# A change to a kernel

A Trainium2 kernel in raw Bass. Each change is traced through the code before it is run; then its result is given, and at the end why.

## The inputs

From the reference program:

~~~python
kernel_name = 'mk_vit_tower_d2_tok_img768_r4_bea04e'
~~~

The reference program's inputs, by name, type and shape:

~~~text
x: float32 [32, 96, 96, 3]
L0_tok_gamma: float32 [3840]
L0_tok_beta: float32 [3840]
L0_tok_W: float32 [3840, 192]
L0_tok_b: float32 [192]
L0_attn_Wq: float32 [192, 192]
L0_attn_bq: float32 [192]
L0_attn_Wk: float32 [192, 192]
L0_attn_bk: float32 [192]
L0_attn_Wv: float32 [192, 192]
L0_attn_bv: float32 [192]
L0_ffn_gate_w: float32 [16, 192]
L0_ffn_shared_wg: float32 [2, 192, 768]
L0_ffn_shared_wu: float32 [2, 192, 768]
L0_ffn_shared_wd: float32 [2, 768, 192]
L0_ffn_wg: float32 [16, 192, 768]
L0_ffn_wu: float32 [16, 192, 768]
L0_ffn_wd: float32 [16, 768, 192]
L1_attn_w_q: float32 [192, 768]
L1_attn_w_k: float32 [192, 768]
L1_attn_w_v: float32 [192, 768]
L1_attn_w_o: float32 [768, 192]
L1_attn_b_o: float32 [192]
L1_ffn_router_w: float32 [8, 192]
L1_ffn_Wg: float32 [8, 768, 192]
L1_ffn_Wu: float32 [8, 768, 192]
L1_ffn_Wd: float32 [8, 192, 768]
~~~

## The kernel

This version passes the check below. Parts that the changes do not touch are left out, as marked.

~~~python
import numpy as np
import concourse.bass as bass
from concourse import mybir
from concourse.alu_op_type import AluOpType as ALU
ACT = mybir.ActivationFunctionType
AX = mybir.AxisListType
F32 = mybir.dt.float32
BF16 = mybir.dt.bfloat16
F16 = mybir.dt.float16
U32 = mybir.dt.uint32
BATCH, IMG, CH, PATCH, D = 32, 96, 3, 16, 192
SIDE = IMG // PATCH
# ... lines 13 to 16 left out
G = PER * SEQ
NT = -(-BATCH // PER)
PAD_TOKENS = NT * G
LAST = TOKENS - (NT - 1) * G
KD = 96
TAP_CHUNKS = 8
HEADS = 12
HD = (16, 64)
INNER = (HEADS * HD[0], HEADS * HD[1])
HIDDEN = 768
HC = HIDDEN // 128
EXPERTS = (16, 8)
BT = 96
BLOCK = 2 * BT
# ... lines 31 to 33 left out
MASKED = -(2.0 ** 100)
X_SCALE, W_SCALE = 16.0, 64.0
XW = 1 / (X_SCALE * W_SCALE)
QKV_SCALE = 16.0
P_SCALE = 4096.0
def tap_table():
# ... lines 40 to 46 left out
    rows, counts = [], []
    for n, taps in sorted(classes.items()):
        taps = taps + [None] * (-len(taps) % TAP_CHUNKS)
        for i in range(0, len(taps), TAP_CHUNKS):
            rows.append(taps[i:i + TAP_CHUNKS])
            counts.append(n)
    return rows, counts
TAPS, TAP_COUNTS = tap_table()
TP = len(TAPS)
C_IDENT = 0
# ... lines 57 to 60 left out
C_THRESH = C_IOTA_B + max(BLOCKS)
N_THRESH = -(-TOKENS // BLOCK)
C_PIDX = C_THRESH + N_THRESH
# ... lines 64 to 70 stand in the diff
    c[:, C_IDENT:C_IDENT + 128] = np.eye(128)
    c[:, C_UPPER:C_UPPER + G] = p[:, None] < np.arange(G)[None, :]
    c[:, C_ONES:C_ONES + 128] = 1
    c[:, C_IOTA_E:C_IOTA_E + max(EXPERTS)] = np.arange(max(EXPERTS))
    c[:, C_IOTA_B:C_IOTA_B + max(BLOCKS)] = np.arange(max(BLOCKS))
    c[:, C_THRESH:C_THRESH + N_THRESH] = BLOCK * np.arange(N_THRESH)
    c[:, C_PIDX] = p
    c[LAST:, C_INVALID + NT - 1] = 100
# ... lines 79 to 85 stand in the diff
    def sb(name, shape, dt=F32):
        return nc.alloc_sbuf_tensor(name, shape, dt)
    def sem(name):
# ... lines 89 to 91 left out
    ps = nc.alloc_psum_tensor("ps", [128, 8, 512], F32)
    cst = sb("cst", [128, C_ALL])
    h = sb("h", [G, NT, D])
# ... lines 95 to 101 stand in the diff
    rstd = sb("rstd", [G, NT])
    var = sb("var", [G, NT])
    rinv = sb("rinv", [G, NT])
    ident = cst[:, C_IDENT:C_IDENT + 128]
    ones = cst[:, C_ONES:C_ONES + 128]
    big = sb("big", [128, TAP_CHUNKS * 5 * D])
    w5_sb = big[:TP, :].rearrange("p (c g n) -> p c g n", c=TAP_CHUNKS, g=5)
# ... lines 109 to 121 left out
    ah, al = sb("ah", [128, 2, W_COLS[1]], F16), sb("al", [128, 2, W_COLS[1]], F16)
# ... lines 123 to 127 left out
    qkh = work[:, 0:o_qkl].bitcast(F16).rearrange("p (q n) -> p q n", q=4)
    qkl = work[:, o_qkl:o_prob].bitcast(F16).rearrange("p (q n) -> p q n", q=4)
    prob = work[:G, o_prob:o_pth].rearrange("p (n t) -> p n t", n=HEADS)
    pth = work[:G, o_pth:o_ptl].bitcast(F16).rearrange("p (n t) -> p n t", n=HEADS)
    ptl = work[:G, o_ptl:o_ctx].bitcast(F16).rearrange("p (n t) -> p n t", n=HEADS)
# ... lines 133 to 138 stand in the diff
    rs = sb("rs", [G, HEADS])
    graw = [sb(f"graw{l}", [KD, 2, EXPERTS[l]]) for l in range(2)]
    gh = [sb(f"gh{l}", [KD, 2, EXPERTS[l]], F16) for l in range(2)]
    gl = [sb(f"gl{l}", [KD, 2, EXPERTS[l]], F16) for l in range(2)]
    wraw = sb("wraw", [KD, 4, HIDDEN])
    half = 4 * HIDDEN // 2
    wah = [shared[:KD, s * half:(s + 1) * half].bitcast(F16).rearrange("p (q n) -> p q n", q=4) for s in range(2)]
    wal = [shared[:KD, (2 + s) * half:(3 + s) * half].bitcast(F16).rearrange("p (q n) -> p q n", q=4)
# ... lines 147 to 172 left out
    xgh, xgl = sb("xgh", [KD, 2, 2, BLOCK], F16), sb("xgl", [KD, 2, 2, BLOCK], F16)
# ... lines 174 to 176 left out
    hsh = big[:, 0:HC * 4 * G].rearrange("p (m t) -> p m t", m=HC)
    yg = big[:G, 0:2 * NT * D].rearrange("p (k t n) -> p k t n", k=2, t=NT)
# ... lines 179 to 185 left out
    s_const_set, s_zfill, s_setup, s_weff = sem("s_const_set"), sem("s_zfill"), sem("s_setup"), sem("s_weff")
    s_const_ps, s_crow, s_crep, s_cs = sem("s_const_ps"), sem("s_crow"), sem("s_crep"), sem("s_cs")
# ... lines 188 to 193 left out
    A = [{n: sem(f"a{l}_{n}") for n in a_names + (("ctp", "cte", "op") if l else ())} for l in range(2)]
    m_names = ("lgp", "oh", "cnt", "ex", "exr", "idx", "scat", "comb", "ydone")
    M = [{n: sem(f"m{l}_{n}") for n in m_names + (() if l else ("gup", "silu", "mul", "dnp", "dne"))}
         for l in range(2)]
    b_names = ("tp", "teh", "te", "wh", "wl", "gu", "sl", "hm", "dn", "ye")
    B = [{n: sem(f"b{l}_{n}") for n in b_names} for l in range(2)]
    w_in = [sems(f"b{l}_w", 4) for l in range(2)]
    xg_in, wd_in, y_out, g_y = ([sems(f"b{l}_{n}", 2) for l in range(2)] for n in ("xg", "wd", "yo", "gy"))
# ... lines 202 to 224 left out
    def wait_from(eng, s, value):
        if not isinstance(value, int) or value > 0:
            eng.wait_ge(s, value)
# ... lines 228 to 231 left out
    with block:
        @block.sync
        def _(sp):
# ... lines 235 to 238 left out
            sp.dma_start(cst[:, :], const).then_inc(s_const, 16)
# ... lines 240 to 259 left out
            for l in range(2):
# ... lines 261 to 276 left out
                def step(n, s, k, more):
# ... lines 278 to 281 left out
                    if isinstance(n, int) and n == 0:
# ... lines 283 to 286 left out
                    if not isinstance(n, int) or n >= 1:
                        load_down(n - 1, 1 - s)
                    if not isinstance(n, int) or n >= 3:
                        store_y(n - 3, 1 - s)
                over_blocks(pairs, step)(sp)
# ... lines 292 to 297 left out
            for t in range(NT):
                rows = G if t < NT - 1 else LAST
                sp.wait_ge(M[1]["comb"], t + 1)
                sp.dma_start(out[t * G:t * G + rows, :], h[:rows, t, :]).then_inc(s_out, 16)
            sp.wait_ge(s_out, 16 * NT)
        @block.gpsimd
        def _(pool):
            constants = [(zero[:, :], 0.0), (xh[KD:, :, :], 0.0), (xh[KD:KD + 1, 1, :], X_SCALE), (xl[KD:, :, :], 0.0)]
            for l in range(2):
                constants += [(vh[l][:, :, HD[l]:], QKV_SCALE), (vl[l][:, :, HD[l]:], 0.0)]
            for n, (to, value) in enumerate(constants):
                nc.gpsimd.memset(to, value).then_inc(s_const_set, 1)
                pool.wait_ge(s_const_set, n + 1)
            pool.wait_ge(t_in[1], 16)
            pool.dma_start(araw[0], a0_w).then_inc(s_attw[0], 16)
            for l, src in ((0, gate0), (1, gate1)):
# ... lines 314 to 319 stand in the diff
                    pool.wait_ge(t_in[n % 2], 16 * (n // 2 + 1))
                pool.dma_start(slots_dram[lo:lo + 768, :].rearrange("(p r) n -> p (r n)", r=6), zero[:, :]
                               ).then_inc(s_zfill, 16)
            splits = 0
            def split(high, low, raw, done):
                nonlocal splits
                splits += 1
                nc.gpsimd.tensor_scalar(raw, raw, W_SCALE, None, ALU.mult).then_inc(s_high, 1)
                pool.wait_ge(s_high, 2 * splits - 1)
                nc.gpsimd.tensor_copy(high, raw).then_inc(s_high, 1)
                pool.wait_ge(s_high, 2 * splits)
                nc.gpsimd.tensor_tensor(low, raw, high, ALU.subtract).then_inc(done, 1)
# ... lines 332 to 346 left out
            for l in range(2):
# ... lines 348 to 351 left out
                for t in range(NT):
                    rows = G if t < NT - 1 else LAST
                    for k in range(2):
                        nc.gpsimd.indirect_dma_start(
                            out=slots_dram, out_offset=bass.IndirectOffsetOnAxis(ap=slot_i[:rows, k, t:t + 1], axis=0),
                            in_=xn[:rows, t, :], in_offset=None).then_inc(m["scat"], 16)
# ... lines 358 to 360 left out
                for t in range(NT):
                    for k in range(2):
                        if t:
                            pool.wait_ge(g_y[l][k], 16 * t)
                        nc.gpsimd.indirect_dma_start(
                            out=yg[:, k, t, :], out_offset=None, in_=slots_dram,
                            in_offset=bass.IndirectOffsetOnAxis(ap=slot_i[:, k, t:t + 1], axis=0)
                            ).then_inc(g_y[l][k], 16)
        @block.tensor
        def _(pe):
            pe.wait_ge(s_beta, 16)
            n = 0
            for c in range(TAP_CHUNKS):
                if c % 2 == 0:
                    pe.wait_ge(s_w5[c // 2], 16)
                for g in range(5):
                    mm = nc.tensor.matmul(ps[:1, 5, 0:D], b5_sb[:, c, g:g + 1], w5_sb[:, c, g, :],
                                          start=n == 0, stop=n == 5 * TAP_CHUNKS - 1)
                    n += 1
            mm.then_inc(s_const_ps, 1)
            pe.wait_ge(s_const, 16)
            pe.wait_ge(s_weff, 1)
            def tile(t, s, k):
                pe.wait_ge(t_in[s], 16 * (k + 1))
                pe.wait_ge(t_h[s], k)
                for c in range(TAP_CHUNKS):
                    nc.tensor.matmul(ps[:G, s, 0:D + 1], xc[:, s, c, :], weff[:, c, :],
                                     start=c == 0, stop=c == TAP_CHUNKS - 1)
                pe.wait_ge(t_red[s], k + 1)
                nc.tensor.matmul(ps[:G, s, D + 1:D + 2], xss[:, s, :], cst[:TP, C_COUNT:C_COUNT + 1],
                                 start=True, stop=True).then_inc(t_mm[s], 1)
# ... lines 392 to 399 left out
            def product(out, left, right, start, stop):
                for n, (a, b) in enumerate(((0, 0), (0, 1), (1, 0))):
                    mm = nc.tensor.matmul(out, left[a], right[b], start=start and n == 0, stop=stop and n == 2)
                return mm
            def turn(i):
                for t in range(NT):
# ... lines 406 to 408 left out
                    for c in range(2):
                        mm = nc.tensor.transpose(ps[:KD, t % 4, c * G:(c + 1) * G],
                                                 xn[:, t, c * KD:(c + 1) * KD], ident[:G, :G])
                    mm.then_inc(n_tp, 1)
# ... lines 413 to 422 stand in the diff
                    else:
                        pe.wait_ge(a["qkl"], sets * g + q - 1)
                    for j in range(3):
                        n = 3 * q + j
                        for c in range(2):
                            mm = product(ps[:, 4 + q % 2, j * G:(j + 1) * G],
                                         [w[:, c, n * 128:(n + 1) * 128] for w in (ah, al)],
                                         [x[:, c, bass.ds(g * G, G)] for x in (xh, xl)], c == 0, c == 1)
                    mm.then_inc(a["qkp"], 1)
                def project_v(g):
                    pe.wait_ge(a["qkl"], sets * (g + 1))
                    w, o = INNER[l] // (l + 1), 2 * 384 * (l + 1)
                    for b in range(l + 1):
                        for c in range(2):
                            mm = product(ps[:G, 4 + b, 0:w], [x[:, c, bass.ds(g * G, G)] for x in (xh, xl)],
# ... lines 438 to 482 stand in the diff
                    if not isinstance(g, int) or g < NT - 1:
                        pe.wait_ge(a["ve"], g + 2)
                    for j in range(6):
                        mm = nc.tensor.transpose(ps[:, 4 + j // 3, (j % 3) * G:(j % 3 + 1) * G],
                                                 ctx[:, j * 128:(j + 1) * 128], ident[:G, :G])
                        if j % 3 == 2:
                            mm.then_inc(a["ctp"], 1)
                def project_out(g):
                    for j in range(6):
                        if j == 0:
                            pe.wait_ge(a["cte"], 2 * g + 2)
# ... lines 494 to 501 stand in the diff
                    if more:
                        for q in range(2):
                            if before:
                                pe.wait_ge(a["cte"], 2 * g - 1 + q)
# ... lines 506 to 521 stand in the diff
                body(0, True, True)
                with pe.Fori(1, NT - 1) as g:
                    body(g, True)
                body(NT - 1, False)
# ... lines 526 to 529 left out
            def experts(l):
                m, b = M[l], B[l]
                E = EXPERTS[l]
                pe.wait_ge(s_gate_split, 2)
                for t in range(NT):
                    for c in range(2):
                        mm = product(ps[:G, 0, t * E:(t + 1) * E],
                                     [x[:KD, c, t * G:(t + 1) * G] for x in (xh, xl)],
                                     (gh[l][:, c, :], gl[l][:, c, :]), c == 0, c == 1)
                mm.then_inc(m["lgp"], 1)
                pe.wait_ge(m["oh"], 1)
                nc.tensor.matmul(ps[:G, 4, 0:NT * E], cst[:G, C_UPPER:C_UPPER + G],
# ... lines 542 to 546 left out
                if l == 0:
# ... lines 548 to 550 left out
                    def down(e, gi):
                        nonlocal ny
                        pe.wait_ge(m["mul"], HC * (3 * e + gi + 1))
                        for j, t in enumerate(GROUPS[gi]):
                            if ny >= 4:
                                pe.wait_ge(m["dne"], ny - 3)
                            for q in range(HC):
                                mm = nc.tensor.matmul(ps[:G, 4 + ny % 4, 0:D], hsh[:, q, j * G:(j + 1) * G],
                                                      wd[:, e, q, :], start=q == 0, stop=q == HC - 1)
                            mm.then_inc(m["dnp"], 1)
                            ny += 1
                    for e in range(2):
                        for gi, tiles in enumerate(GROUPS):
                            lo, w = tiles[0] * G, len(tiles) * G
                            pe.wait_ge(s_shared_split, 4 * (e + 1))
                            for q in range(HC):
                                if n >= 2:
                                    pe.wait_ge(m["mul"], n - 1)
                                for u in range(2):
                                    for c in range(2):
                                        mm = product(ps[:, 2 * (n % 2) + u, 0:w],
                                                     [m_[:, 2 * c + u, q * 128:(q + 1) * 128] for m_ in (wah[e], wal[e])],
                                                     [x[:KD, c, lo:lo + w] for x in (xh, xl)], c == 0, c == 1)
                                mm.then_inc(m["gup"], 1)
# ... lines 575 to 577 left out
                def turn_x(n, s, k):
                    pe.wait_ge(xg_in[l][s], 16 * (k + 1))
                    wait_from(pe, b["te"], n - 1)
                    for c in range(2):
                        for j in range(2):
                            mm = nc.tensor.transpose(ps[:KD, 4 + s, c * BLOCK + j * BT:c * BLOCK + (j + 1) * BT],
                                                     xg[:, s, j, c * KD:(c + 1) * KD], ident[:BT, :BT])
                    mm.then_inc(b["tp"], 1)
                def gate_up(n, s, k):
                    pe.wait_ge(b["wl"], 4 * (n + 1))
                    pe.wait_ge(b["te"], n + 1)
                    for third in range(3):
                        pair = (s + third) % 2
                        wait_from(pe, b["hm"], 3 * n + third - 1)
                        for u in range(2):
                            for i in range(2):
                                q = 2 * third + i
                                for c in range(2):
                                    mm = product(ps[:, 2 * pair + u, i * BLOCK:(i + 1) * BLOCK],
                                                 [w[:, 2 * c + u, q * 128:(q + 1) * 128] for w in (wah[s], wal[s])],
                                                 (xgh[:, s, c, :], xgl[:, s, c, :]), c == 0, c == 1)
                        mm.then_inc(b["gu"], 1)
                def down_y(n, s, k):
# ... lines 601 to 603 left out
                    for j in range(2):
                        for q in range(HC):
                            mm = nc.tensor.matmul(ps[:BT, 6 + s, j * D:(j + 1) * D], hb[:, s, q, j * BT:(j + 1) * BT],
                                                  wd[:, s, q, :], start=q == 0, stop=q == HC - 1)
                    mm.then_inc(b["dn"], 1)
                def step(n, s, k, more):
# ... lines 610 to 624 left out
        def _(act):
# ... lines 626 to 646 left out
            def evacuate_turned(i):
                for t in range(NT):
                    act.wait_ge(n_tp, NT * i + t + 1)
                    nc.scalar.mul(xh[:KD, :, t * G:(t + 1) * G],
                                  ps[:KD, t % 4, 0:2 * G].rearrange("p (c t) -> p c t", c=2), X_SCALE
                                  ).then_inc(n_xh, 1)
            def split_piece(l, n, s, p, used):
                act.wait_ge(w_in[l][p], 16 * (n + 1))
                used()
                nc.scalar.mul(wah[s][:, p, :], wraw[:, p, :], W_SCALE).then_inc(B[l]["wh"], 1)
            def attention(l):
# ... lines 658 to 666 stand in the diff
                    w = HEADS // (l + 1)
                    for b in range(l + 1):
                        op = nc.scalar.mul(vh[l][:, b * w:(b + 1) * w, 0:HD[l]],
                                           ps[:G, 4 + b, 0:w * HD[l]].rearrange("p (h d) -> p h d", h=w),
                                           XW * QKV_SCALE)
                    op.then_inc(a["vh"], 1)
                def take_context(g):
                    for i in range(2):
# ... lines 675 to 706 stand in the diff
                body(0, True, True)
                with act.Fori(1, NT - 1) as g:
                    body(g, True)
# ... lines 710 to 712 left out
            def experts(l):
                m, b = M[l], B[l]
                E = EXPERTS[l]
# ... lines 716 to 718 left out
                if l == 0:
                    n = 0
                    for e in range(2):
                        for tiles in GROUPS:
                            w = len(tiles) * G
                            for q in range(HC):
                                act.wait_ge(m["gup"], n + 1)
                                if n >= 2:
                                    act.wait_ge(m["mul"], n - 1)
                                nc.scalar.activation(silu[:, n % 2, 0:w], ps[:, 2 * (n % 2), 0:w], ACT.Silu,
                                                     scale=XW
# ... lines 730 to 733 left out
                def free(n):
                    if isinstance(n, int) and n < 2:
# ... lines 736 to 739 left out
                def take_x(n, s):
                    act.wait_ge(b["tp"], n + 1)
                    free(n)
                    nc.scalar.mul(xgh[:, s, :, :].rearrange("p c t -> p (c t)"), ps[:KD, 4 + s, 0:2 * BLOCK], X_SCALE
# ... lines 744 to 755 left out
                def step(n, s, k, more):
# ... lines 757 to 763 left out
                    if not isinstance(n, int) or n >= 1:
# ... lines 765 to 768 left out
                over_blocks(pairs, step)(act)
# ... lines 770 to 778 left out
        def _(dve):
            count = [0]
            def link(op, before=None):
                op.then_inc(dve_own, 1)
                if before is None:
                    count[0] += 1
                    dve.wait_ge(dve_own, count[0])
                else:
                    dve.wait_ge(dve_own, before + 1)
            dve.wait_ge(s_gamma, 16)
            for c in range(0, TAP_CHUNKS, 2):
                dve.wait_ge(s_w5[c // 2], 16)
                dve.wait_ge(s_fold, c + 2)
                for g in range(1, 5):
                    for cc in (c, c + 1):
                        op = nc.vector.scalar_tensor_tensor(out=weff[:, cc, 0:D], in0=w5_sb[:, cc, g, :],
                                                            scalar=g5_sb[:, cc, g:g + 1], in1=weff[:, cc, 0:D],
                                                            op0=ALU.mult, op1=ALU.add)
                    link(op)
            dve.wait_ge(s_const, 16)
            nc.vector.tensor_copy(weff[:, :, D:D + 1],
# ... lines 800 to 806 stand in the diff
            def tile(t, s, k):
                dve.wait_ge(t_sq[s], k + 1)
                dve.wait_ge(t_mm[s], k)
                nc.vector.tensor_reduce(xss[:, s, :], xsq[:, s, :, :].rearrange("p c t -> p t c"), AX.X, ALU.add
                                        ).then_inc(t_red[s], 1)
            alternating(dve, 0, NT, tile)
            def inverse_root(n):
                link(nc.vector.reciprocal(rinv[:, :], var[:, :]))
                dve.sem_inc(s_var, 1)
                dve.wait_ge(s_root, n)
                link(nc.vector.tensor_tensor(rinv[:, :], rstd[:, :], rstd[:, :], ALU.mult))
                link(nc.vector.tensor_tensor(rinv[:, :], rinv[:, :], var[:, :], ALU.mult))
                link(nc.vector.tensor_scalar(rinv[:, :], rinv[:, :], -0.5, 1.5, ALU.mult, ALU.add))
                link(nc.vector.tensor_tensor(rstd[:, :], rstd[:, :], rinv[:, :], ALU.mult))
# ... lines 821 to 825 left out
            link(nc.vector.tensor_scalar(tst[:, :, :], tst[:, :, :], 1.0 / FEATURES, None, ALU.mult))
            link(nc.vector.tensor_tensor(var[:, :], tst[:, :, 0], tst[:, :, 0], ALU.mult))
            link(nc.vector.tensor_tensor(var[:, :], tst[:, :, 1], var[:, :], ALU.subtract))
            link(nc.vector.tensor_scalar(var[:, :], var[:, :], TOK_EPS, None, ALU.add))
            inverse_root(1)
            link(nc.vector.scalar_tensor_tensor(out=shift[:, :], in0=tst[:, :, 0], scalar=-1.0, in1=rstd[:, :],
                                                op0=ALU.mult, op1=ALU.mult))
            for t in range(NT):
                op = nc.vector.scalar_tensor_tensor(out=h[:, t, :], in0=h[:, t, :], scalar=rstd[:, t:t + 1],
                                                    in1=cs_sb[:, 1, :], op0=ALU.mult, op1=ALU.add)
            link(op)
            for t in range(NT):
                op = nc.vector.scalar_tensor_tensor(out=h[:, t, :], in0=cs_sb[:, 0, :], scalar=shift[:, t:t + 1],
                                                    in1=h[:, t, :], op0=ALU.mult, op1=ALU.add)
            link(op)
            def split_piece(l, n, s, p):
                dve.wait_ge(B[l]["wh"], 4 * n + p + 1)
                nc.vector.scalar_tensor_tensor(out=wal[s][:, p, :], in0=wraw[:, p, :], scalar=W_SCALE,
                                               in1=wah[s][:, p, :], op0=ALU.mult, op1=ALU.subtract
                                               ).then_inc(B[l]["wl"], 1)
            def normalise(i):
# ... lines 847 to 854 left out
                for t in range(NT):
                    nc.vector.tensor_scalar(xn[:, t, :], h[:, t, :], mv[:, t, 0:1], rstd[:, t:t + 1],
                                            ALU.subtract, ALU.mult).then_inc(n_xn, 1)
                for t in range(NT):
                    dve.wait_ge(n_xh, NT * i + t + 1)
                    nc.vector.scalar_tensor_tensor(
                        out=xl[:KD, :, t * G:(t + 1) * G],
                        in0=ps[:KD, t % 4, 0:2 * G].rearrange("p (c t) -> p c t", c=2), scalar=X_SCALE,
                        in1=xh[:KD, :, t * G:(t + 1) * G], op0=ALU.mult, op1=ALU.subtract).then_inc(n_xt, 1)
                if i == 2:
                    dve.wait_ge(s_wo, 32)
                    link(nc.vector.tensor_tensor(h[:, :, :], h[:, :, :],
                                                 bo[:, :].unsqueeze(1).to_broadcast([G, NT, D]), ALU.add))
# ... lines 868 to 879 stand in the diff
                    for b in range(l + 1):
                        op = nc.vector.scalar_tensor_tensor(
                            out=vl[l][:, b * w:(b + 1) * w, 0:hd],
                            in0=ps[:G, 4 + b, 0:w * hd].rearrange("p (h d) -> p h d", h=w),
# ... lines 884 to 890 stand in the diff
                def take_out(g):
                    dve.wait_ge(a["op"], g + 1)
# ... lines 893 to 925 stand in the diff
                                            ).then_inc(a["ctx"], 1)
                    if l == 0:
                        dve.wait_ge(a["ctx"], g + 1)
                        nc.vector.tensor_tensor(row(g), row(g), ctx[:, 0:D], ALU.add).then_inc(a["out"], 1)
                    if more:
                        take_v(g + 1)
                for q in range(sets):
                    take_qk(0, q)
# ... lines 934 to 940 left out
                count[0] = first_own + own_n * NT
                dve.wait_ge(a["out"], NT)
            def route(l):
                m, E, NB = M[l], EXPERTS[l], BLOCKS[l]
                iota_e = cst[:, C_IOTA_E:C_IOTA_E + E]
                dve.wait_ge(m["lgp"], 1)
                link(nc.vector.tensor_scalar(lg[:, :, 0:E], ps[:G, 0, 0:NT * E].rearrange("p (t e) -> p t e", e=E),
                                             XW, None, ALU.mult))
# ... lines 949 to 951 left out
                nc.vector.tensor_tensor(tmp[:, 0, :, 0:E], lg[:, :, 0:E],
                                        m8[:, :, 0:1].to_broadcast([G, NT, E]), ALU.subtract)
                nc.vector.tensor_tensor(pw[:, 1, :], m8[:, :, 1], m8[:, :, 0], ALU.subtract).then_inc(m["ex"], 1)
# ... lines 955 to 957 left out
                for k in range(2):
                    op = nc.vector.tensor_tensor(idxf[:, k, :], i8[:, :, k], cst[:G, C_INVALID:C_INVALID + NT], ALU.add)
                link(op)
                for k in range(2):
                    op = nc.vector.tensor_tensor(oh[:, k, :, 0:E], iota_e[:G, :].unsqueeze(1).to_broadcast([G, NT, E]),
                                                 idxf[:, k, :].unsqueeze(2).to_broadcast([G, NT, E]), ALU.is_equal)
# ... lines 964 to 1014 left out
            def experts(l):
                m, b = M[l], B[l]
                route(l)
                if l == 0:
                    n = ny = 0
                    for e in range(2):
                        for gi, tiles in enumerate(GROUPS):
                            w = len(tiles) * G
                            for q in range(HC):
# ... lines 1024 to 1027 left out
                                nc.vector.scalar_tensor_tensor(out=hsh[:, q, 0:w], in0=ps[:, 2 * (n % 2) + 1, 0:w],
                                                               scalar=XW, in1=silu[:, n % 2, 0:w], op0=ALU.mult,
                                                               op1=ALU.mult).then_inc(m["mul"], 1)
# ... lines 1031 to 1042 left out
                def take_x(n, s):
                    dve.wait_ge(b["teh"], n + 1)
                    nc.vector.scalar_tensor_tensor(out=xgl[:, s, :, :].rearrange("p c t -> p (c t)"),
                                                   in0=ps[:KD, 4 + s, 0:2 * BLOCK], scalar=X_SCALE,
                                                   in1=xgh[:, s, :, :].rearrange("p c t -> p (c t)"),
                                                   op0=ALU.mult, op1=ALU.subtract).then_inc(b["te"], 1)
                def multiply(n, s, third):
# ... lines 1050 to 1052 left out
                    nc.vector.scalar_tensor_tensor(
                        out=hb[:, s, 2 * third:2 * third + 2, :].rearrange("p q t -> p (q t)"),
                        in0=ps[:, 2 * pair + 1, 0:2 * BLOCK], scalar=XW, in1=silu[:, pair, 0:2 * BLOCK],
                        op0=ALU.mult, op1=ALU.mult).then_inc(b["hm"], 1)
                def step(n, s, k, more):
# ... lines 1058 to 1068 left out
                for t in range(NT):
                    for k in range(2):
# ... lines 1071 to 1075 left out
                        else:
                            op.then_inc(m["comb"], 1)
                dve.wait_ge(m["comb"], NT)
# ... lines 1079 to 1083 left out
def kernel(**inputs):
# ... lines 1085 to 1089 left out
    def parts(w):
# ... lines 1091 to 1094 left out
    for p, row in enumerate(TAPS):
# ... lines 1096 to 1108 left out
    for p, row in enumerate(TAPS):
# ... lines 1110 to 1153 left out
~~~

## The check

Each version is built for the chip and then run in the instruction-level simulator with its race detector on. The run must end, and the outputs must be finite and agree with the reference within bounds. A version can fail by a data race, a semaphore race, a deadlock, NaN or inf, wrong values, a read of memory that it has not written, or a refusal by the build. The simulator fills memory that was never written with NaN and refuses most reads of bytes that still belong to an earlier tile.

## Change 1, to the kernel above

~~~diff
--- before.py
+++ after.py
@@ -64,7 +64,7 @@
 C_INVALID = C_PIDX + 1
 C_COUNT = C_INVALID + NT
 C_MASK = C_COUNT + 1
-C_ALL = C_MASK + 3 * G
+C_ALL = C_MASK + 4 * G
 def shape_constants():
     c = np.zeros((128, C_ALL), np.float32)
     p = np.arange(128)
@@ -79,7 +79,7 @@
     c[:TP, C_COUNT] = TAP_COUNTS
     image = np.arange(G) // SEQ
     other = image[:, None] != image[None, :]
-    c[:G, C_MASK:] = np.tile(np.where(other, MASKED, 0.0), (1, 3))
+    c[:G, C_MASK:] = np.tile(np.where(other, MASKED, 0.0), (1, 4))
     return c
 def program(nc, const, xcol, w5, gamma5, beta5, tok_b, a0_w, a1_w, a1_wo, a1_bo, gate0, gate1,
             sh_wa, sh_wd, e0_wa, e0_wd, e1_wa, e1_wd, slots_dram, out):
@@ -95,7 +95,7 @@
     xn = sb("xn", [G, NT, D])
     xh, xl = sb("xh", [128, 2, PAD_TOKENS], F16), sb("xl", [128, 2, PAD_TOKENS], F16)
     identb = sb("identb", [G, G], BF16)
-    maskb = sb("maskb", [G, 3 * G], BF16)
+    maskb = sb("maskb", [G, 4 * G], BF16)
     zero = sb("zero", [128, 6 * D])
     st6 = sb("st6", [G, NT, 6])
     mv = sb("mv", [G, NT, 2])
@@ -133,6 +133,8 @@
     ctx = work[:G, o_ctx:o_ctxT]
     ctxT = work[:, o_ctxT:o_ctxT + 6 * G].rearrange("p (j t) -> p j t", j=6)
     araw = [work[:, 0:2 * w].rearrange("p (c n) -> p c n", c=2) for w in W_COLS]
+    kdh = big[:, 0:6 * G].bitcast(F16).rearrange("p (c h t) -> p c h t", c=3, h=4)
+    kdl = big[:, 6 * G:12 * G].bitcast(F16).rearrange("p (c h t) -> p c h t", c=3, h=4)
     vh = [sb(f"vh{l}", [G, HEADS, HD[l] + 1], F16) for l in range(2)]
     vl = [sb(f"vl{l}", [G, HEADS, HD[l] + 1], F16) for l in range(2)]
     mx = sb("mx", [G, HEADS])
@@ -314,6 +316,9 @@
                 pool.dma_start(graw[l][:, :, :], src).then_inc(s_gatew, 16)
             pool.dma_start(wo[:, :, :], a1_wo).then_inc(s_wo, 16)
             pool.dma_start(bo[:, :], a1_bo).then_inc(s_wo, 16)
+            pool.wait_ge(s_weff, 1)
+            pool.wait_ge(s_const_ps, 1)
+            nc.gpsimd.memset(big[:, 0:12 * G], 0.0).then_inc(s_const_set, 1)
             for lo in range(0, SLOTS, 6 * 128):
                 n = lo // 768 + 2
                 if n < NT:
@@ -413,10 +418,9 @@
                 pe.wait_ge(n_xt, NT * (i + 1))
             def attention(l):
                 a, hd, sets = A[l], HD[l], 2 * (l + 1)
-                per = 4 // (l + 1)
                 pe.wait_ge(s_att_split, l + 1)
                 pe.wait_ge(s_setup, 1)
-                pe.wait_ge(s_const_set, 8)
+                pe.wait_ge(s_const_set, 9)
                 def project_qk(g, q):
                     if q < 2:
                         wait_from(pe, a["ve"], g)
@@ -438,45 +442,47 @@
                                          [m[:, c, o + b * w:o + (b + 1) * w] for m in (ah, al)],
                                          c == 0, c == 1)
                     mm.then_inc(a["vp"], 1)
-                def scores(g, half):
-                    if half == 0:
+                def scores(g, i):
+                    if i == 0:
                         pe.wait_ge(a["qkl"], sets * (g + 1))
-                    wait_from(pe, a["ptl"], 2 * g - 1 + half if not isinstance(g, int) or g else 0)
-                    for b in (2 * half, 2 * half + 1):
-                        nc.tensor.matmul(ps[:G, b, 0:3 * G], identb[:, :], maskb[:, :], start=True, stop=False,
-                                         skip_group_check=True)
-                    for pos in range(3):
-                        for b in (2 * half, 2 * half + 1):
-                            head = 4 * pos + b
-                            chunk, r = head // per, (head % per) * (128 // per)
+                    wait_from(pe, a["ptl"], 3 * g - 2 + i if not isinstance(g, int) or g else 0)
+                    nc.tensor.matmul(ps[:G, i, 0:4 * G], identb[:, :], maskb[:, :], start=True, stop=False,
+                                     skip_group_check=True)
+                    for n, parts in enumerate(((0, 0), (0, 1), (1, 0))):
+                        x = (qkh, qkl)[parts[0]]
+                        if l == 0:
+                            y = (kdh, kdl)[parts[1]]
+                            mm = nc.tensor.matmul(ps[:G, i, 0:4 * G], x[:, 0, i * G:(i + 1) * G],
+                                                  y[:, i, :, :].rearrange("p h t -> p (h t)"),
+                                                  start=False, stop=n == 2, skip_group_check=True)
+                            continue
+                        y = (qkh, qkl)[parts[1]]
+                        for j in range(4):
+                            chunk, r = (4 * i + j) // 2, (j % 2) * hd
                             qs, js = chunk // 3, chunk % 3
-                            for i, (x, y) in enumerate(((qkh, qkh), (qkh, qkl), (qkl, qkh))):
-                                mm = nc.tensor.matmul(ps[:G, b, pos * G:(pos + 1) * G],
-                                                      x[r:r + hd, qs, js * G:(js + 1) * G],
-                                                      y[r:r + hd, sets // 2 + qs, js * G:(js + 1) * G],
-                                                      start=False, stop=pos == 2 and i == 2,
-                                                      skip_group_check=True)
+                            mm = nc.tensor.matmul(ps[:G, i, j * G:(j + 1) * G],
+                                                  x[r:r + hd, qs, js * G:(js + 1) * G],
+                                                  y[r:r + hd, 2 + qs, js * G:(js + 1) * G],
+                                                  start=False, stop=n == 2 and j == 3, skip_group_check=True)
                     mm.then_inc(a["score"], 1)
-                def turn_probs(g, half):
-                    pe.wait_ge(a["exp"], 2 * g + 1 + half)
-                    for n in range(6 * half, 6 * half + 6):
-                        b, pos = n // 3, n % 3
-                        mm = nc.tensor.transpose(ps[:G, b, pos * G:(pos + 1) * G], prob[:, n, :], ident[:G, :G])
+                def turn_probs(g, i):
+                    pe.wait_ge(a["exp"], 3 * g + 1 + i)
+                    for j in range(4):
+                        mm = nc.tensor.transpose(ps[:G, i, j * G:(j + 1) * G], prob[:, 4 * i + j, :], ident[:G, :G])
                     mm.then_inc(a["ptp"], 1)
-                def mix(g, half):
-                    pe.wait_ge(a["ptl"], 2 * g + 1 + half)
-                    if half == 0:
+                def mix(g, i):
+                    pe.wait_ge(a["ptl"], 3 * g + 1 + i)
+                    if i == 0:
                         pe.wait_ge(a["ve"], g + 1)
                         wait_from(pe, a["ctx"], g)
                         if l == 1:
                             wait_from(pe, a["out"], g)
                     per_bank = HEADS // (l + 1)
-                    for n in range(6 * half, 6 * half + 6):
-                        head = 4 * (n % 3) + n // 3
+                    for head in range(4 * i, 4 * i + 4):
                         o = (head % per_bank) * (hd + 1)
-                        mm = product(ps[:G, 6 + head // per_bank, o:o + hd + 1], (pth[:, n, :], ptl[:, n, :]),
+                        mm = product(ps[:G, 6 + head // per_bank, o:o + hd + 1], (pth[:, head, :], ptl[:, head, :]),
                                      (vh[l][:, head, :], vl[l][:, head, :]), True, True)
-                    if half:
+                    if i == 2:
                         mm.then_inc(a["pv"], 1)
                 def turn_context(g):
                     pe.wait_ge(a["ctx"], g + 1)
@@ -494,8 +500,8 @@
                         mm = nc.tensor.matmul(ps[:G, 6, 0:D], ctxT[:, j, :], wo[:, j, :], start=j == 0, stop=j == 5)
                     mm.then_inc(a["op"], 1)
                 def body(g, more, first=False):
-                    scores(g, 0)
-                    scores(g, 1)
+                    for i in range(3):
+                        scores(g, i)
                     before = l == 1 and not first
                     if before:
                         turn_context(g - 1)
@@ -506,16 +512,15 @@
                             project_qk(g + 1, q)
                     if before:
                         project_out(g - 1)
-                    turn_probs(g, 0)
-                    if more and l == 1:
-                        project_qk(g + 1, 2)
-                    turn_probs(g, 1)
-                    if more and l == 1:
-                        project_qk(g + 1, 3)
+                    for i in range(3):
+                        turn_probs(g, i)
+                        if more and l == 1 and i < 2:
+                            project_qk(g + 1, 2 + i)
                     mix(g, 0)
                     if more:
                         project_v(g + 1)
                     mix(g, 1)
+                    mix(g, 2)
                 for q in range(sets):
                     project_qk(0, q)
                 project_v(0)
@@ -658,9 +663,16 @@
                 a, sets = A[l], 2 * (l + 1)
                 def take_qk(g, q):
                     if q == 0:
-                        wait_from(act, a["score"], 2 * g)
+                        wait_from(act, a["score"], 3 * g)
                     act.wait_ge(a["qkp"], sets * g + q + 1)
-                    nc.scalar.mul(qkh[:, q, :], ps[:, 4 + q % 2, 0:3 * G], XW * QKV_SCALE).then_inc(a["qkh"], 1)
+                    if l == 0 and q == 1:
+                        for j in range(4):
+                            rows = slice(32 * j, 32 * j + 32)
+                            op = nc.scalar.mul(kdh[rows, :, j, :], ps[rows, 5, 0:3 * G].rearrange("p (c t) -> p c t", c=3),
+                                               XW * QKV_SCALE)
+                    else:
+                        op = nc.scalar.mul(qkh[:, q, :], ps[:, 4 + q % 2, 0:3 * G], XW * QKV_SCALE)
+                    op.then_inc(a["qkh"], 1)
                 def take_v(g):
                     act.wait_ge(a["vp"], g + 1)
                     wait_from(act, a["pv"], g)
@@ -675,32 +687,32 @@
                         act.wait_ge(a["ctp"], 2 * g + 1 + i)
                         nc.scalar.copy(ctxT[:, 3 * i:3 * i + 3, :].rearrange("p j t -> p (j t)"),
                                        ps[:, 4 + i, 0:3 * G]).then_inc(a["cte"], 1)
-                def exponentials(g, half):
-                    act.wait_ge(a["sub"], 2 * g + 1 + half)
-                    part = prob[:, 6 * half:6 * half + 6, :]
+                def exponentials(g, i):
+                    act.wait_ge(a["sub"], 3 * g + 1 + i)
+                    part = prob[:, 4 * i:4 * i + 4, :]
                     nc.scalar.activation(part, part, ACT.Exp, scale=float(HD[l]) ** -0.5 / QKV_SCALE ** 2
                                          ).then_inc(a["exp"], 1)
                 def take_probs(g, i):
                     if i == 0:
                         wait_from(act, a["pv"], g)
-                    act.wait_ge(a["ptp"], 2 * g + 1 + i)
-                    nc.scalar.mul(pth[:, 6 * i:6 * i + 6, :].rearrange("p (b j) t -> p b (j t)", b=2),
-                                  ps[:G, 2 * i:2 * i + 2, 0:3 * G], P_SCALE).then_inc(a["pth"], 1)
+                    act.wait_ge(a["ptp"], 3 * g + 1 + i)
+                    nc.scalar.mul(pth[:, 4 * i:4 * i + 4, :].rearrange("p j t -> p (j t)"),
+                                  ps[:G, i, 0:4 * G], P_SCALE).then_inc(a["pth"], 1)
                 def body(g, more, first=False):
                     if l == 1 and not first:
                         take_context(g - 1)
-                    for half in range(2):
-                        exponentials(g, half)
-                        if more:
-                            take_qk(g + 1, half)
-                    for half in range(2):
-                        take_probs(g, half)
-                        if more and l == 1:
-                            take_qk(g + 1, 2 + half)
+                    for i in range(3):
+                        exponentials(g, i)
+                        if more and i < 2:
+                            take_qk(g + 1, i)
+                    for i in range(3):
+                        take_probs(g, i)
+                        if more and l == 1 and i < 2:
+                            take_qk(g + 1, 2 + i)
                     if more:
                         take_v(g + 1)
                 act.wait_ge(s_setup, 1)
-                act.wait_ge(s_const_set, 8)
+                act.wait_ge(s_const_set, 9)
                 for q in range(sets):
                     take_qk(0, q)
                 take_v(0)
@@ -800,7 +812,7 @@
                                   cst[:TP, C_COUNT:C_COUNT + 1].unsqueeze(2).to_broadcast([TP, TAP_CHUNKS, 1])
                                   ).then_inc(s_weff, 1)
             nc.vector.tensor_copy(identb[:, :], cst[:G, C_IDENT:C_IDENT + G])
-            nc.vector.tensor_copy(maskb[:, :], cst[:G, C_MASK:C_MASK + 3 * G]).then_inc(s_setup, 1)
+            nc.vector.tensor_copy(maskb[:, :], cst[:G, C_MASK:C_MASK + 4 * G]).then_inc(s_setup, 1)
             dve.wait_ge(s_const_ps, 1)
             dve.wait_ge(s_tokb, 16)
             nc.vector.tensor_tensor(crow[:, :], ps[:1, 5, 0:D], tokb_sb[:, :], ALU.add).then_inc(s_crow, 1)
@@ -868,12 +880,20 @@
             def attention(l):
                 a, hd, sets = A[l], HD[l], 2 * (l + 1)
                 dve.wait_ge(s_setup, 1)
-                dve.wait_ge(s_const_set, 8)
+                dve.wait_ge(s_const_set, 9)
                 def take_qk(g, q):
                     dve.wait_ge(a["qkh"], sets * g + q + 1)
-                    nc.vector.scalar_tensor_tensor(out=qkl[:, q, :], in0=ps[:, 4 + q % 2, 0:3 * G],
-                                                   scalar=XW * QKV_SCALE, in1=qkh[:, q, :], op0=ALU.mult,
-                                                   op1=ALU.subtract).then_inc(a["qkl"], 1)
+                    if l == 0 and q == 1:
+                        for j in range(4):
+                            rows = slice(32 * j, 32 * j + 32)
+                            op = nc.vector.scalar_tensor_tensor(
+                                out=kdl[rows, :, j, :], in0=ps[rows, 5, 0:3 * G].rearrange("p (c t) -> p c t", c=3),
+                                scalar=XW * QKV_SCALE, in1=kdh[rows, :, j, :], op0=ALU.mult, op1=ALU.subtract)
+                    else:
+                        op = nc.vector.scalar_tensor_tensor(out=qkl[:, q, :], in0=ps[:, 4 + q % 2, 0:3 * G],
+                                                            scalar=XW * QKV_SCALE, in1=qkh[:, q, :], op0=ALU.mult,
+                                                            op1=ALU.subtract)
+                    op.then_inc(a["qkl"], 1)
                 def take_v(g):
                     dve.wait_ge(a["vh"], g + 1)
                     w = HEADS // (l + 1)
@@ -884,7 +904,7 @@
                             scalar=XW * QKV_SCALE, in1=vh[l][:, b * w:(b + 1) * w, 0:hd], op0=ALU.mult,
                             op1=ALU.subtract)
                     op.then_inc(a["ve"], 1)
-                own_n = 3
+                own_n = 4
                 first_own = count[0]
                 def row(g):
                     return h[:, bass.ds(g, 1), :].rearrange("p a n -> p (a n)")
@@ -893,33 +913,32 @@
                     nc.vector.tensor_tensor(row(g), ps[:G, 6, 0:D], row(g), ALU.add).then_inc(a["out"], 1)
                 def body(g, more, first=False):
                     own = first_own + own_n * g
-                    for half in range(2):
-                        banks = slice(2 * half, 2 * half + 2)
-                        scores = ps[:G, banks, 0:3 * G].rearrange("p b (j t) -> p b j t", j=3)
-                        maxima = mx[:, 6 * half:6 * half + 6].rearrange("p (b j) -> p b j", b=2)
-                        dve.wait_ge(a["score"], 2 * g + 1 + half)
-                        link(nc.vector.tensor_reduce(maxima, scores, AX.X, ALU.max), own + half)
-                        nc.vector.tensor_tensor(
-                            prob[:, 6 * half:6 * half + 6, :].rearrange("p (b j) t -> p b j t", b=2), scores,
-                            maxima.unsqueeze(3).to_broadcast([G, 2, 3, G]), ALU.subtract).then_inc(a["sub"], 1)
-                        if more:
-                            take_qk(g + 1, half)
+                    for i in range(3):
+                        scores = ps[:G, i, 0:4 * G].rearrange("p (j t) -> p j t", j=4)
+                        maxima = mx[:, 4 * i:4 * i + 4]
+                        dve.wait_ge(a["score"], 3 * g + 1 + i)
+                        link(nc.vector.tensor_reduce(maxima, scores, AX.X, ALU.max), own + i)
+                        nc.vector.tensor_tensor(prob[:, 4 * i:4 * i + 4, :], scores,
+                                                maxima.unsqueeze(2).to_broadcast([G, 4, G]), ALU.subtract
+                                                ).then_inc(a["sub"], 1)
+                        if more and i < 2:
+                            take_qk(g + 1, i)
                     if l == 1 and not first:
                         take_out(g - 1)
-                    for i in range(2):
-                        dve.wait_ge(a["pth"], 2 * g + 1 + i)
+                    for i in range(3):
+                        dve.wait_ge(a["pth"], 3 * g + 1 + i)
                         nc.vector.scalar_tensor_tensor(
-                            out=ptl[:, 6 * i:6 * i + 6, :].rearrange("p (b j) t -> p b (j t)", b=2),
-                            in0=ps[:G, 2 * i:2 * i + 2, 0:3 * G], scalar=P_SCALE,
-                            in1=pth[:, 6 * i:6 * i + 6, :].rearrange("p (b j) t -> p b (j t)", b=2),
+                            out=ptl[:, 4 * i:4 * i + 4, :].rearrange("p j t -> p (j t)"),
+                            in0=ps[:G, i, 0:4 * G], scalar=P_SCALE,
+                            in1=pth[:, 4 * i:4 * i + 4, :].rearrange("p j t -> p (j t)"),
                             op0=ALU.mult, op1=ALU.subtract).then_inc(a["ptl"], 1)
-                        if more and l == 1:
+                        if more and l == 1 and i < 2:
                             take_qk(g + 1, 2 + i)
                     dve.wait_ge(a["pv"], g + 1)
                     nb = l + 1
                     got = ps[:G, 6:6 + nb, 0:HEADS // nb * (hd + 1)].rearrange("p b (h d) -> p b h d", d=hd + 1)
                     rv = rs[:, :].rearrange("p (b h) -> p b h", b=nb)
-                    link(nc.vector.reciprocal(rv, got[:, :, :, hd]), own + 2)
+                    link(nc.vector.reciprocal(rv, got[:, :, :, hd]), own + 3)
                     cv = ctx[:, 0:INNER[l]].rearrange("p (b h d) -> p b h d", b=nb, d=hd)
                     nc.vector.tensor_tensor(cv, got[:, :, :, 0:hd],
                                             rv.unsqueeze(3).to_broadcast([G, nb, HEADS // nb, hd]), ALU.mult
~~~

### Trace

1. Hunks in order.
- `C_ALL`, `c[:G, C_MASK:]`, `maskb`: mask widened from 3G to 4G columns.
- `kdh`, `kdl`: new fp16 views of `big[:, 0:12 * G]`, shape [128, 3, 4, G].
- Pool: waits on `s_weff` and `s_const_ps`, then a memset of `big[:, 0:12 * G]`, a ninth increment of `s_const_set`.
- PE, ACT, DVE attention: wait 8 becomes 9.
- PE `scores`: three groups of four heads in banks 0 to 2, instead of two halves over banks 0 to 3. Layer 0 uses a block-diagonal K; layer 1 uses 64-row slices.
- `turn_probs`, `mix`, `body`: three parts, natural head order.
- ACT and DVE `take_qk`: layer 0, q=1 goes to `kdh`/`kdl` in four 32-row pieces.
- Exponentials, `take_probs`, maxima, `ptl`: three trips, factors of 2 become 3; `own_n` 3 becomes 4.

2. Sizes. SIDE=6 gives 36 patches. PER and SEQ are in lines left out; PER=3, SEQ=36 fits, so G=108. Then 4G=432 fp32 is 1728 bytes, inside one 2 KiB bank. `kdh` takes 648 fp32 columns, or 1296 fp16 = 3*4*108; `kdl` takes the next 648. `big` has 8*5*192=7680 columns. `maskb` grows by G bf16 and `cst` by G fp32, together under 1 KiB per partition.

3. Does the memset destroy `w5_sb` too early? PE's last read carries `mm.then_inc(s_const_ps, 1)`. DVE's folds are followed by `link(op)`, and then the copy that increments `s_weff`. The group-0 fold is ahead of DVE through `dve.wait_ge(s_fold, c + 2)`. Both semaphores are waited on by Pool, so the printed readers are finished. The issuer of the fold is in lines left out; no printed Pool line before the memset does it.

4. Is the count of nine right? `constants` holds four entries plus two per layer: 8. The new memset makes 9, and PE, ACT and DVE all wait for 9 before attention. That orders the zeroing before ACT's first `kdh` write and DVE's first `kdl` write. The off-diagonal blocks are zero rather than unwritten.

5. Does another view overwrite these bytes during attention 0? `hsh` and `yg` overlap them. `hsh` is written by DVE in `experts(0)`, after `dve.wait_ge(a["out"], NT)`; each `out` follows `pv`, hence all scores. `shared` is declared in lines left out, but `wah` is live together with `hsh`, which already covers columns 0 to 2591.

6. Layer 0 arithmetic. Formerly head=4*pos+b used chunk head//4 and row 32*(head%4). Now group i is the chunk and j the row block. `kdh[rows, :, j, :]` puts the K of chunk c in block j, so contracting 128 rows gives head 4i+j. Rows 16 to 31 of each block now enter the sum; the host lines that pack those weight columns are left out. ACT and DVE slices start at 0, 32, 64, 96, and the DVE operation has one PSUM input, which is legal.

7. Score and probability counts. For g=0, `scores(0, i)` has no wait. For g=1 it waits for `ptl` at 1, 2, 3, each freeing exactly bank i. For g=10 it waits for 28, 29, 30, and 30 have been produced by the end of g=9. ACT's `take_qk(g+1, 0)` waits for `score` at 3(g+1), all groups of g, before overwriting `qkh` or `kdh`; DVE follows through `qkh`.

8. Layer 1 order in `body`: PE runs turn 0, project 2, turn 1, project 3, turn 2, mix 0, `project_v`, mix 1, mix 2. ACT alternates `take_probs` 0, `take_qk` 2, `take_probs` 1, `take_qk` 3, `take_probs` 2. DVE alternates likewise. `mix(g, 0)` needs `ptl` 3g+1, and `project_v` needs four `qkl` of g+1, all supplied before DVE waits for `pv`. No cycle appears. DVE has four links per trip: own+0, 1, 2, 3, matching `own_n = 4`.

9. Layer 1 scores: which array rows write which bank? `r = (j % 2) * hd` with hd=64 gives r = 0, 64, 0, 64 for j = 0 to 3. All four outputs go to `ps[:G, i, j * G:(j + 1) * G]`, the same bank i. So consecutive 64-row matmuls come from disjoint row tiles, (0..63) and (64..127), and write columns 0:108 and 108:216 of one bank, in the same partition quadrants.

10. Does queue order close that? The Trainium skill's TensorE page says matmuls in different row groups run concurrently, start to start about 4 ns apart, although they complete in order. Its PSUM page says different row tiles cannot access one PSUM bank at the same time, that software must synchronise them, and that two such writes into one bank × quadrant were measured to raise a collision at four or more columns. Here each has 108 columns.

11. Did anything removed guard it? Before, head=4*pos+b gave r=(b%2)*64 in layer 1 and r=32*b in layer 0. Each bank therefore received its slices from one row tile, and neighbouring matmuls alternated banks 2*half and 2*half+1. The new layer 0 spans all 128 rows and is safe. The new layer 1 drops the pairing: no wait or full-row matmul stands between j=0 and j=1. The mask matmul uses rows 0:108, overlapping both tiles, but it precedes only the first.

12. Remaining: `mix` keeps full-K products; `turn_probs` reads `prob[:, 4 * i + j, :]` after `exp` 3g+1+i, and writes bank i after `sub`. Both hold.

13. Ranking. The counts, aliases and shapes hold on the printed lines. The one rule found broken is in layer 1: row tiles 0 and 64 write the same PSUM bank back to back with nothing between them, on every group. The forecast is a PSUM bank conflict. The doubt is whether the simulator models overlap within TensorE's own queue; if it treats that queue as serial, the version should pass.

Verdict before the run: it fails with a data race (chance of passing: 46 in 100).

### Result

The version failed with a data race.

~~~text
PsumBankConflict: PSUM bank conflict (core 0): PE WRITE(ps) and the earlier PE WRITE(ps) both use PSUM bank 0, partitions 0-31, and nothing orders them: the earlier instruction is PE instruction #3462 and engine PE is only synchronized with PE instructions through #3448. PSUM collision: two Tensor Engine matmuls from different row tiles (stationary operands at SBUF partitions 0 and 64, tiling mode 64x128) write the same PSUM bank quadrant (partitions 0-107 and 0-107) without ordering. The PE array runs different row tiles of one tiling mode concurrently; on trn2 this is NRT error 1004 (PSUM_COLLISION) at 4 or more fp32 columns per matmul and silently wrong sums at 1-2 columns.
Prior Instruction I-3601 :  PE Matmult out=[dt.float32@ps_set:[[4096, 108], [1, 108]]] in=[dt.float16@work_set+648:[[10608, 64], [1, 108]], dt.float16@work_set:[[10608, 64], [1, 108]]] start_tensor_calc=False stop_tensor_calc=False tile_size=(64, 128) tile_position=(0, 0) 
Current Instruction I-3602 :  PE Matmult out=[dt.float32@ps_set+108:[[4096, 108], [1, 108]]] in=[dt.float16@work_set+679560:[[10608, 64], [1, 108]], dt.float16@work_set+678912:[[10608, 64], [1, 108]]] start_tensor_calc=False stop_tensor_calc=False tile_size=(64, 128) tile_position=(64, 0) 
~~~

## Trying a fix

Steps 9 to 11 found this fault. I-3601 is j=0 at tile_position (0, 0); I-3602 is j=1 at (64, 0), at ps_set+108 in bank 0. A repair must order the two row tiles within each layer 1 bank; four heads in three banks cannot separate six and six.

~~~diff
--- before.py
+++ after.py
@@ -194,5 +194,5 @@
     a_names = ("qkp", "qkh", "qkl", "vp", "vh", "ve", "score", "sub", "exp", "ptp", "pth", "ptl", "pv",
                "ctx", "out")
-    A = [{n: sem(f"a{l}_{n}") for n in a_names + (("ctp", "cte", "op") if l else ())} for l in range(2)]
+    A = [{n: sem(f"a{l}_{n}") for n in a_names + (("ctp", "cte", "op", "rowt") if l else ())} for l in range(2)]
     m_names = ("lgp", "oh", "cnt", "ex", "exr", "idx", "scat", "comb", "ydone")
     M = [{n: sem(f"m{l}_{n}") for n in m_names + (() if l else ("gup", "silu", "mul", "dnp", "dne"))}
@@ -449,20 +449,25 @@
                     nc.tensor.matmul(ps[:G, i, 0:4 * G], identb[:, :], maskb[:, :], start=True, stop=False,
                                      skip_group_check=True)
-                    for n, parts in enumerate(((0, 0), (0, 1), (1, 0))):
-                        x = (qkh, qkl)[parts[0]]
-                        if l == 0:
-                            y = (kdh, kdl)[parts[1]]
-                            mm = nc.tensor.matmul(ps[:G, i, 0:4 * G], x[:, 0, i * G:(i + 1) * G],
-                                                  y[:, i, :, :].rearrange("p h t -> p (h t)"),
-                                                  start=False, stop=n == 2, skip_group_check=True)
-                            continue
-                        y = (qkh, qkl)[parts[1]]
-                        for j in range(4):
-                            chunk, r = (4 * i + j) // 2, (j % 2) * hd
-                            qs, js = chunk // 3, chunk % 3
-                            mm = nc.tensor.matmul(ps[:G, i, j * G:(j + 1) * G],
-                                                  x[r:r + hd, qs, js * G:(js + 1) * G],
-                                                  y[r:r + hd, 2 + qs, js * G:(js + 1) * G],
-                                                  start=False, stop=n == 2 and j == 3, skip_group_check=True)
+                    for side in range(l + 1):
+                        if side == 1:
+                            pe.wait_ge(a["rowt"], 3 * g + 1 + i)
+                        for n, parts in enumerate(((0, 0), (0, 1), (1, 0))):
+                            x = (qkh, qkl)[parts[0]]
+                            if l == 0:
+                                y = (kdh, kdl)[parts[1]]
+                                mm = nc.tensor.matmul(ps[:G, i, 0:4 * G], x[:, 0, i * G:(i + 1) * G],
+                                                      y[:, i, :, :].rearrange("p h t -> p (h t)"),
+                                                      start=False, stop=n == 2, skip_group_check=True)
+                                continue
+                            y = (qkh, qkl)[parts[1]]
+                            for j in (side, side + 2):
+                                chunk, r = (4 * i + j) // 2, side * hd
+                                qs, js = chunk // 3, chunk % 3
+                                mm = nc.tensor.matmul(ps[:G, i, j * G:(j + 1) * G],
+                                                      x[r:r + hd, qs, js * G:(js + 1) * G],
+                                                      y[r:r + hd, 2 + qs, js * G:(js + 1) * G],
+                                                      start=False, stop=n == 2 and j == 3, skip_group_check=True)
+                        if l == 1 and side == 0:
+                            mm.then_inc(a["rowt"], 1)
                     mm.then_inc(a["score"], 1)
                 def turn_probs(g, i):
~~~

In layer 1 each bank receives the slices of rows 0 to 63, then a completion wait, then those of rows 64 to 127. The new count rises once per group, so 3 * g + 1 + i matches it, and the increment precedes its wait. Successive groups use different banks. Risks are one more semaphore, likely affordable, and a wrong value or a layer 1 ordering fault that the early stop hid. Chance of passing: 87 in 100.

The patched version passed the check.

The run confirms that the wait on `rowt` orders the two row tiles in each bank, and that the counts, the added semaphore (a guess at left-out lines when handed in) and layer 1 values pass; the patched version was not run on a chip. The patch cures the fault and keeps the three-part scheme. Ordering is not the only repair, as the text before the patch has it: a zero-padded K that contracts all 128 rows, as in layer 0, would leave no row tiles to order. It gives up the overlap of the 64-row tiles within a group. The printed lines show no other place to mend.

## Why change 1 failed

The deciding rule is on the Trainium skill's PSUM page: two TensorE writes from different row tiles of one tiling mode must not meet in one bank and quadrant without ordering, and software has to supply that order.

Before the change, `head = 4 * pos + b` tied the start row to the bank alone, so the unordered slice matmuls of a bank shared one row tile.

A chip would be harmed: the page reports error 1004 at four or more fp32 columns per matmul.

The trace in hindsight. Steps 9 to 11 decided it. Step 11 is false where it says "neighbouring matmuls alternated banks": the old inner loop over `i` issued three matmuls into one bank before moving to the other. Its main point stands, since `r` depended on `b` alone. Step 7 is false where it says that for g=0 `scores(0, i)` has no wait: `scores(0, 0)` waits on `qkl`, and only the `ptl` wait is absent.

Step 2 assumed PER=3 and SEQ=36, whose lines are left out; the 108 columns in the message confirm G. Step 5 inferred the place of `shared`, and step 6 left the weight packing open; the patched version keeps both and passes. The result settles step 13's doubt: the checker does model overlap of row tiles inside TensorE's own queue. The trace named no second fault, and the patched version showed none.

To carry over. When matmuls that contract fewer than 128 rows are regrouped over PSUM banks, list each one's stationary start partition beside its bank and quadrants. Two row tiles of one tiling mode that write one bank and quadrant need ordering, which TensorE's queue alone does not give.
